# DLRM compressed interaction tower with dense top layers, forward pass

A Trainium2 kernel in raw Bass, and a series of changes to it. Each change is traced through the code, then its result is given.

The kernel walks 16 batch tiles in 4 groups of embedding dimensions, which gives 64 slots of 15 jobs each. In a slot the tensor engine broadcasts field values into the three-deep PSUM buffer `bb`, ScalarE and VectorE form squares or products in `z`, ScalarE rounds them into `zh`, and VectorE and GpSimd compute the remainders `zl`. The tensor engine then weighs both parts into `y0p` and `y1p`. VectorE accumulates the rectified results in `acc0` and `acc1`, and `finish` folds each through `tmp0` or `tmp1` into a 128-column block of `htb` or `hta`, which the top matmuls read at the end. Every order between instructions comes from hand-counted semaphores and from each engine's own queue.

## The inputs

The reference program's inputs, by name, type and shape:

~~~text
dense_ctx: float32 [2048, 16]
ids: int32 [2048, 39]
tbl_0: float32 [125000, 16]
tbl_1: float32 [1250, 16]
tbl_2: float32 [1250, 16]
tbl_3: float32 [1000, 16]
tbl_4: float32 [125000, 16]
tbl_5: float32 [1250, 16]
tbl_6: float32 [1000, 16]
tbl_7: float32 [1000, 16]
tbl_8: float32 [1000, 16]
tbl_9: float32 [12500, 16]
tbl_10: float32 [1000, 16]
tbl_11: float32 [125000, 16]
tbl_12: float32 [12500, 16]
tbl_13: float32 [12500, 16]
tbl_14: float32 [125000, 16]
tbl_15: float32 [125000, 16]
tbl_16: float32 [1000, 16]
tbl_17: float32 [12500, 16]
tbl_18: float32 [125000, 16]
tbl_19: float32 [125000, 16]
tbl_20: float32 [1250, 16]
tbl_21: float32 [1000, 16]
tbl_22: float32 [1000, 16]
tbl_23: float32 [1000, 16]
tbl_24: float32 [12500, 16]
tbl_25: float32 [12500, 16]
tbl_26: float32 [12500, 16]
tbl_27: float32 [12500, 16]
tbl_28: float32 [125000, 16]
tbl_29: float32 [1000, 16]
tbl_30: float32 [1250, 16]
tbl_31: float32 [125000, 16]
tbl_32: float32 [125000, 16]
tbl_33: float32 [1000, 16]
tbl_34: float32 [125000, 16]
tbl_35: float32 [125000, 16]
tbl_36: float32 [125000, 16]
tbl_37: float32 [125000, 16]
tbl_38: float32 [12500, 16]
W_top1: float32 [208, 512]
b_top1: float32 [512]
W_top2: float32 [512, 256]
b_top2: float32 [256]
W_top3: float32 [256, 1]
L0_rec_W0: float32 [128, 1521]
L0_rec_b0: float32 [128]
L0_rec_W1: float32 [128, 2496]
L0_rec_b1: float32 [128]
~~~

## The kernel

This version passes the check below.

~~~python
from contextlib import ExitStack
import numpy as np
import concourse.bass as bass
from concourse import mybir
F32 = mybir.dt.float32
F32R = mybir.dt.float32r
BF16 = mybir.dt.bfloat16
I32 = mybir.dt.int32
ALU = mybir.AluOpType
ACT = mybir.ActivationFunctionType
AX_X = mybir.AxisListType.X
B, F, D = 2048, 39, 16
P = 128
BT = B // P
DG = 4
G = D // DG
NT = BT * G
C = DG * P
H0 = 64
PARTS = 3
KX = PARTS * F
NPAIR = F * (F - 1) // 2
NSQ = NPAIR + F
Q_FULL = NSQ // P
Q_REST = NSQ - Q_FULL * P
NQ = Q_FULL + 1
NP1 = (F + 1) // 2
N1, N2, DENSE = 512, 256, 16
ORDER = [("q", 0), ("q", 1), ("p", 0), ("p", 1), ("p", 2), ("q", 2), ("p", 3), ("p", 4), ("q", 3),
         ("p", 5), ("p", 6), ("p", 7), ("x", 0), ("p", 8), ("p", 9)]
HEAD = [("x", 0), ("x", 1), ("q", 0), ("q", 1), ("q", 2), ("q", 3)]
J, JH = len(ORDER), len(HEAD)
LAG = 4
NB = 3
NZ = 6
assert J * G % NB == 0 and J * G % NZ == 0 and JH % NB == 0 and JH % NZ == 0
QJ = [n for n, j in enumerate(ORDER) if j[0] == "q"]
PJ = [n for n, j in enumerate(ORDER) if j[0] == "p"]
XJ = ORDER.index(("x", 0))
GATHER_AT = list(range(13))
assert len(GATHER_AT) * 3 == F
SPLIT_AT = 5
Y0_AT = QJ[-1] + LAG + 1
Y1_AT = LAG
def lo_on_pool(r, job):
    return job in ([("p", 1), ("p", 5), ("p", 8)] if r != 2 else
                   [("q", 1), ("p", 1), ("p", 3), ("q", 3), ("p", 6), ("p", 8)])
GATHER_AFTER = ("p", 8)
assert lo_on_pool(2, GATHER_AFTER)
def t_has_gathers(t):
    return not isinstance(t, int) or t < NT - 7
def lo_count(r, pool, upto=J):
    return sum(1 for j in ORDER[:upto] if j[0] != "x" and lo_on_pool(r, j) == pool)
def kind_count(kind, upto=J):
    return sum(1 for j in ORDER[:upto] if j[0] == kind)
LO_POOL = [lo_count(r, True) for r in range(G)]
LO_DVE = [lo_count(r, False) for r in range(G)]
ZJ = J - 1
ZH_ = JH - 2
def exists(t, kind):
    return not isinstance(t, int) or t < NT - {"p": 0, "q": 1, "x": 2}[kind]
def missing(t, n, kinds, chosen=lambda job: True):
    if not isinstance(t, int):
        return 0
    return sum(1 for u in range(NT - 2, t + 1) for j in ORDER[:n + 1 if u == t else J]
               if j[0] in kinds and not exists(u, j[0]) and chosen(j))
def bcast_done(t, n):
    if n < 0:
        return bcast_done(t - 1, n + J)
    return t * J + (JH + n + 1 - missing(t, n, "qx"))
def main_done(t, n):
    if n < 0:
        return main_done(t - 1, n + J)
    return t * ZJ + (ZH_ + n + 1 - kind_count("x", n + 1) - missing(t, n, "q"))
def prods_done(t, n):
    if n < 0:
        return prods_done(t - 1, n + J)
    return t * (NP1 // 2) + kind_count("p", n + 1)
hi_done = main_done
def lo_done(t, bt, r, n, pool):
    each = LO_POOL if pool else LO_DVE
    base = 0 if pool else ZH_
    lack = missing(t, n, "q", lambda job: lo_on_pool(G - 1, job) == pool)
    return bt * sum(each) + (base + sum(each[:r]) + lo_count(r, pool, n + 1) - lack)
def pair_runs():
    at, out = 0, []
    for h in range(F - 1):
        out.append((h, at))
        at += F - 1 - h
    return out
def selections():
    sel = np.zeros((F, (NQ + NP1) * P), np.float32)
    for h, at in pair_runs():
        for m in range(h + 1, F):
            sel[h, at + m - h - 1] = sel[m, at + m - h - 1] = 1
    for h in range(F):
        sel[h, NPAIR + h] = 1
    rest = sel[:, Q_FULL * P:NSQ].copy()
    sel[:, NSQ:NSQ + Q_REST] = rest
    for k in range(NP1):
        for j in range(2):
            sel[min(2 * k + j, F - 1), (NQ + k) * P + j * H0:(NQ + k) * P + (j + 1) * H0] = 1
    return np.tile(sel, (PARTS, 1))
def dlrm_cin_tower(nc, dense, ids, tables, wt1, bt1, wt2, bt2, wt3, w0, b0, w1, b1,
                   sel_d, identb_d, identf_d, out):
    with ExitStack() as ctx:
        def sb(name, shape, dt, where=ctx):
            return where.enter_context(nc.sbuf_tensor(name, shape, dt))
        def sem(name):
            return ctx.enter_context(nc.semaphore(name))
        sel = sb("sel", [KX, (NQ + NP1) * P], BF16)
        identb = sb("identb", [P, P], BF16)
        identf = sb("identf", [P, P], F32)
        idx = sb("idx", [P, F], I32)
        xg = sb("xg", [P, F, D], F32)
        res1 = sb("res1", [P, F, D], F32)
        res2 = sb("res2", [P, F, D], F32)
        xs = sb("xs", [P, PARTS, F, D], BF16)
        xt = sb("xt", [KX, 4, C], BF16)
        y2 = sb("y2", [P, 2, C], F32)
        qh = sb("qh", [P, NQ, P], F32R)
        ql = sb("ql", [P, NQ, P], F32R)
        ph = sb("ph", [P, NP1, P], F32R)
        pl = sb("pl", [P, NP1, P], F32R)
        acc0 = sb("acc0", [P, C], F32)
        acc1 = sb("acc1", [P, C], F32)
        tmp0 = sb("tmp0", [P, C // 2], F32)
        tmp1 = sb("tmp1", [P, C // 2], F32)
        bias0 = sb("bias0", [P, 1], F32)
        bias1 = sb("bias1", [P, 1], F32)
        nb0 = sb("nb0", [P, 1], F32)
        nb1 = sb("nb1", [P, 1], F32)
        db0 = sb("db0", [P, 1], F32)
        db1 = sb("db1", [P, 1], F32)
        hta = sb("hta", [P, B], F32)
        htb = sb("htb", [P, B], F32)
        wa = sb("wa", [P, N1], F32)
        wb = sb("wb", [P, N1], F32)
        w2s = sb("w2s", [P, N1 // P, N2], F32)
        w3s = sb("w3s", [P, N2 // P], F32)
        bt1s = sb("bt1s", [P, N1 // P], F32)
        bt2s = sb("bt2s", [P, N2 // P], F32)
        dn = sb("dn", [P, BT, DENSE], F32)
        h1 = sb("h1", [P, N1 // P, C], F32)
        h2 = sb("h2", [P, N2 // P, C], F32)
        ys = sb("ys", [1, B], F32)
        with ExitStack() as scratch:
            w0s = sb("w0s", [P, F * F], F32, scratch)
            w1s = sb("w1s", [P, H0 * F], F32, scratch)
            pk = sb("pk", [P, NQ * P], F32, scratch)
            rsum = sb("rsum", [P, 3, F], F32, scratch)
            pkh = sb("pkh", [P, NQ * P], F32R, scratch)
            pkl = sb("pkl", [P, NQ * P], F32R, scratch)
            w1h = sb("w1h", [P, F, H0], F32R, scratch)
            w1l = sb("w1l", [P, F, H0], F32R, scratch)
            lastp = sb("lastp", [P, 2, P], F32, scratch)
            lastq = sb("lastq", [P, 2, P], F32, scratch)
        z = sb("z", [P, NZ, 2 * C], F32)
        zh = sb("zh", [P, NZ, 2 * C], F32R)
        zl = sb("zl", [P, NZ, 2 * C], F32R)
        bb = ctx.enter_context(nc.psum_tensor("bb", [P, NB, 2 * C], F32))
        y0p = ctx.enter_context(nc.psum_tensor("y0p", [P, C], F32))
        y1p = ctx.enter_context(nc.psum_tensor("y1p", [P, C], F32))
        s_w0 = sem("s_w0")
        s_w1 = sem("s_w1")
        s_const = sem("s_const")
        s_small = sem("s_small")
        s_top = sem("s_top")
        s_ids = sem("s_ids")
        s_gather = sem("s_gather")
        s_prep = sem("s_prep")
        s_wsplit = sem("s_wsplit")
        s_turn = sem("s_turn")
        s_turned_a = sem("s_turned_a")
        s_turned_v = sem("s_turned_v")
        s_zero = sem("s_zero")
        s_bias = sem("s_bias")
        s_part = sem("s_part")
        s_res = sem("s_res")
        s_bcast = sem("s_bcast")
        s_xt = sem("s_xt")
        s_sq = sem("s_sq")
        s_prod = sem("s_prod")
        s_hi = sem("s_hi")
        s_lod = sem("s_lod")
        s_lop = sem("s_lop")
        s_main = sem("s_main")
        s_y2 = sem("s_y2")
        s_acc0 = sem("s_acc0")
        s_acc1 = sem("s_acc1")
        s_half0 = sem("s_half0")
        s_half1 = sem("s_half1")
        s_ht0 = sem("s_ht0")
        s_ht1 = sem("s_ht1")
        s_m1 = sem("s_m1")
        s_m2 = sem("s_m2")
        s_m3 = sem("s_m3")
        s_a1 = sem("s_a1")
        s_a2 = sem("s_a2")
        s_a3 = sem("s_a3")
        s_out = sem("s_out")
        w1v = w1s[:, :].rearrange("o (h m) -> o m h", h=H0)
        w0v = w0s[:, :].rearrange("o (h m) -> o h m", h=F)
        NTURN_Q = 2 * NQ
        turns = []
        for k in range(NP1 - 1):
            turns += [(w1h[:, 2 * k:2 * k + 2, :].rearrange("o m h -> o (m h)"), ph[:, k, :]), (w1l[:, 2 * k:2 * k + 2, :].rearrange("o m h -> o (m h)"), pl[:, k, :])]
        turns += [(lastp[:, 0, :], ph[:, NP1 - 1, :]), (lastp[:, 1, :], pl[:, NP1 - 1, :])]
        for c in range(NQ - 1):
            turns += [(pkh[:, c * P:(c + 1) * P], qh[:, c, :]), (pkl[:, c * P:(c + 1) * P], ql[:, c, :])]
        turns += [(lastq[:, 0, :], qh[:, NQ - 1, :]), (lastq[:, 1, :], ql[:, NQ - 1, :])]
        TG = 2 * C // P
        groups = [turns[i:i + TG] for i in range(0, len(turns), TG)]
        NG = len(groups)
        def chunks(job):
            kind, n = job
            if kind == "q":
                return [2 * n, 2 * n + 1] if n < Q_FULL // 2 else [NQ - 1]
            return [2 * n, 2 * n + 1]
        def wide(job):
            return len(chunks(job)) * C
        block = ctx.enter_context(nc.Block())
        @block.sync
        def _(sp):
            sp.dma_start(idx[:, :], ids[0:P, :]).then_inc(s_ids, 16)
            sp.dma_start(w1s[:, :], w1).then_inc(s_w1, 16)
            sp.dma_start(w0s[:, :], w0).then_inc(s_w0, 16)
            sp.dma_start(identf[:, :], identf_d).then_inc(s_const, 16)
            sp.dma_start(identb[:, :], identb_d).then_inc(s_const, 16)
            sp.dma_start(sel[:, :], sel_d).then_inc(s_const, 16)
            sp.dma_start(bias0[:, :], b0.rearrange("(p a) -> p a", a=1)).then_inc(s_small, 16)
            sp.dma_start(bias1[:, :], b1.rearrange("(p a) -> p a", a=1)).then_inc(s_small, 16)
            sp.dma_start(bt1s[:, :], bt1.rearrange("(k p) -> p k", p=P),
                         allow_slow_non_contiguous=True).then_inc(s_small, 16)
            sp.dma_start(bt2s[:, :], bt2.rearrange("(k p) -> p k", p=P),
                         allow_slow_non_contiguous=True).then_inc(s_small, 16)
            sp.dma_start(w3s[:, :], wt3.rearrange("(k p) a -> p (k a)", p=P),
                         allow_slow_non_contiguous=True).then_inc(s_small, 16)
            sp.dma_start(dn[:, :, :], dense.rearrange("(t p) n -> p t n", p=P)).then_inc(s_top, 16)
            sp.dma_start(wa[:, :], wt1[H0:H0 + P, :]).then_inc(s_top, 16)
            sp.dma_start(w2s[:, :, :], wt2.rearrange("(k p) n -> p k n", p=P)).then_inc(s_top, 16)
            sp.wait_ge(s_zero, 2)
            sp.dma_start(wb[H0:P, :], wt1[0:H0, :]).then_inc(s_top, 16)
            sp.dma_start(wb[0:DENSE, :], wt1[H0 + P:H0 + P + DENSE, :]).then_inc(s_top, 16)
            with sp.Fori(1, BT) as b:
                sp.wait_ge(s_gather, b * (16 * F))
                sp.dma_start(idx[:, :], ids[bass.ts(b, P), :]).then_inc(s_ids, 16)
            sp.wait_ge(s_a3, G)
            sp.dma_start(out.rearrange("b a -> a b"), ys[:, :]).then_inc(s_out, 16)
            sp.wait_ge(s_out, 16)
        @block.gpsimd
        def _(pool):
            def gather(f):
                pool.indirect_dma_start(xg[:, f, :], None, tables[f],
                                        bass.IndirectOffsetOnAxis(idx[:, f:f + 1], 0)).then_inc(s_gather, 16)
            def remainders(b):
                pool.wait_ge(s_part, b * 3 + 1)
                pool.tensor_tensor(res1[:, :, :], xg[:, :, :], xs[:, 0, :, :], ALU.subtract).then_inc(s_res, 1)
                pool.wait_ge(s_part, b * 3 + 2)
                pool.wait_ge(s_res, b * 2 + 1)
                pool.tensor_tensor(res2[:, :, :], res1[:, :, :], xs[:, 1, :, :], ALU.subtract).then_inc(s_res, 1)
            def slot(t, bt, r, more):
                for n, job in enumerate(ORDER):
                    if r != 2 and n in GATHER_AT and more:
                        gather((r + 1) % G * len(GATHER_AT) + GATHER_AT.index(n))
                    if r == 2 and n == SPLIT_AT and more:
                        remainders(bt + 1)
                    if job[0] != "x" and exists(t, job[0]) and lo_on_pool(r, job):
                        i = (JH + r * J + n) % NZ
                        w = wide(job)
                        if r == 2 and job == GATHER_AFTER and t_has_gathers(t):
                            pool.wait_ge(s_ids, bt * 16 + 48)
                            pool.wait_ge(s_res, bt * 2 + 4)
                        pool.wait_ge(s_hi, hi_done(t, n))
                        pool.tensor_tensor(zl[:, i, 0:w], z[:, i, 0:w], zh[:, i, 0:w].bitcast(F32),
                                           ALU.subtract).then_inc(s_lop, 1)
            pool.wait_ge(s_ids, 16)
            for f in range(F):
                gather(f)
            remainders(0)
            pool.wait_ge(s_ids, 32)
            pool.wait_ge(s_res, 2)
            for f in range(len(GATHER_AT)):
                gather(f)
            slot(0, 0, 0, True)
            with pool.Fori(0, BT - 2) as b:
                for r in (1, 2, 3):
                    slot(b * G + r, b, r, True)
                slot(b * G + G, b + 1, 0, True)
            for t in range(NT - 7, NT):
                slot(t, t // G, t % G, t < NT - 5)
        @block.scalar
        def _(act):
            def parts(b, last_turn):
                act.wait_ge(s_gather, b * (16 * F) + 16 * F)
                if last_turn is not None:
                    act.wait_ge(s_bcast, last_turn)
                act.activation(xs[:, 0, :, :], xg[:, :, :], ACT.Copy).then_inc(s_part, 1)
                act.wait_ge(s_res, b * 2 + 1)
                act.activation(xs[:, 1, :, :], res1[:, :, :], ACT.Copy).then_inc(s_part, 1)
                act.wait_ge(s_res, b * 2 + 2)
                act.activation(xs[:, 2, :, :], res2[:, :, :], ACT.Copy).then_inc(s_part, 1)
            def take_xt(i, u, ready):
                act.wait_ge(s_bcast, ready)
                act.activation(xt[:, u, :], bb[0:KX, i % NB, 0:C // 2].bitcast(BF16), ACT.Copy)\
                   .then_inc(s_xt, 1)
            def squares(i, w, ready):
                act.wait_ge(s_bcast, ready)
                act.activation(z[:, i % NZ, 0:w], bb[:, i % NB, 0:w], ACT.Square).then_inc(s_sq, 1)
                act.activation(zh[:, i % NZ, 0:w], bb[:, i % NB, 0:w], ACT.Square).then_inc(s_hi, 1)
            def hidden(t, before, u):
                act.wait_ge(s_main, before)
                act.activation(y2[0:H0, u, :], y0p[0:H0, :], ACT.Relu, bias=bias0[0:H0, :])
                act.activation(y2[H0:P, u, :], y0p[0:H0, :], ACT.Relu, bias=bias0[0:H0, :]).then_inc(s_y2, 1)
            def slot(t, bt, r, first=False):
                for n, job in enumerate(ORDER):
                    i = JH + r * J + n
                    if job[0] == "x" and exists(t, "x"):
                        take_xt(i, (r + 2) % 4, bcast_done(t, n))
                    if job[0] == "q" and exists(t, "q"):
                        act.wait_ge(s_main, ZH_ if first and n < NZ else main_done(t, n - NZ))
                        squares(i, wide(job), bcast_done(t, n))
                    if job[0] == "p":
                        w = wide(job)
                        act.wait_ge(s_prod, prods_done(t, n))
                        act.activation(zh[:, i % NZ, 0:w], z[:, i % NZ, 0:w], ACT.Copy).then_inc(s_hi, 1)
                    if r == 2 and n == SPLIT_AT and exists(t, "x"):
                        parts(bt + 1, bcast_done(t, XJ - J))
                    if n == Y0_AT and exists(t, "q"):
                        act.wait_ge(s_prod, prods_done(t, -1))
                        hidden(t, main_done(t, QJ[-1]), (r + 1) % 2)
            act.wait_ge(s_w1, 16)
            act.activation(w1h[:, :, :], w1v, ACT.Copy).then_inc(s_wsplit, 1)
            act.wait_ge(s_prep, 3)
            act.activation(pkh[:, :], pk[:, :], ACT.Copy, scale=0.5).then_inc(s_wsplit, 1)
            for g in range(0, NG, 2):
                act.wait_ge(s_turn, g + 1)
                for j, (_, dst) in enumerate(groups[g]):
                    last = act.activation(dst, bb[:, g % NB, j * P:(j + 1) * P], ACT.Copy)
                last.then_inc(s_turned_a, 1)
            parts(0, None)
            for n, job in enumerate(HEAD):
                if job[0] == "x":
                    take_xt(n, job[1], n + 1)
                else:
                    squares(n, wide(job), n + 1)
            hidden(-1, ZH_, 0)
            slot(0, 0, 0, first=True)
            with act.Fori(0, BT - 2) as b:
                for r in (1, 2, 3):
                    slot(b * G + r, b, r)
                slot(b * G + G, b + 1, 0)
            for t in range(NT - 7, NT):
                slot(t, t // G, t % G)
            for g in range(G):
                for k in range(N1 // P):
                    act.wait_ge(s_m1, g * (N1 // P) + k + 1)
                    if g and k == 0:
                        act.wait_ge(s_m2, g * (N2 // P))
                    act.activation(h1[:, k, :], bb[:, k % NB, 0:C], ACT.Relu, bias=bt1s[:, k:k + 1])\
                       .then_inc(s_a1, 1)
                for k in range(N2 // P):
                    act.wait_ge(s_m2, g * (N2 // P) + k + 1)
                    if g and k == 0:
                        act.wait_ge(s_m3, g)
                    act.activation(h2[:, k, :], bb[:, k, C:2 * C], ACT.Relu, bias=bt2s[:, k:k + 1])\
                       .then_inc(s_a2, 1)
                act.wait_ge(s_m3, g + 1)
                act.activation(ys[:, g * C:(g + 1) * C], y0p[0:1, :], ACT.Copy).then_inc(s_a3, 1)
        @block.vector
        def _(dve):
            def low(i, w, ready):
                dve.wait_ge(s_hi, ready)
                dve.tensor_tensor(zl[:, i % NZ, 0:w], z[:, i % NZ, 0:w], zh[:, i % NZ, 0:w].bitcast(F32),
                                  ALU.subtract).then_inc(s_lod, 1)
            def direct0(u, bt, r, ready):
                dve.wait_ge(s_main, ready)
                y = y0p[H0:P, :]
                if r == 0:
                    if not (isinstance(u, int) and u == 0):
                        dve.wait_ge(s_half0, bt)
                    dve.tensor_scalar(acc0[H0:P, :], y, nb0[H0:P, :], None, ALU.max).then_inc(s_acc0, 1)
                else:
                    dve.wait_ge(s_acc0, u)
                    dve.scalar_tensor_tensor(out=acc0[H0:P, :], in0=y, scalar=nb0[H0:P, :],
                                             in1=acc0[H0:P, :], op0=ALU.max, op1=ALU.add).then_inc(s_acc0, 1)
            def direct1(u, bt, r, ready):
                dve.wait_ge(s_main, ready)
                if r == 0:
                    if not (isinstance(u, int) and u == 0):
                        dve.wait_ge(s_half1, bt)
                    dve.tensor_scalar(acc1[:, :], y1p[:, :], nb1[:, :], None, ALU.max).then_inc(s_acc1, 1)
                else:
                    dve.wait_ge(s_acc1, u)
                    dve.scalar_tensor_tensor(out=acc1[:, :], in0=y1p[:, :], scalar=nb1[:, :],
                                             in1=acc1[:, :], op0=ALU.max, op1=ALU.add).then_inc(s_acc1, 1)
            def finish(bt, rows, acc, tmp, db, ht, s_acc, s_half, s_ht):
                dve.wait_ge(s_acc, bt * G + G)
                if not (isinstance(bt, int) and bt == 0):
                    dve.wait_ge(s_ht, bt)
                dve.tensor_tensor(tmp[rows, :], acc[rows, 0:C // 2], acc[rows, C // 2:C], ALU.add).then_inc(s_half, 1)
                dve.wait_ge(s_half, bt + 1)
                dve.scalar_tensor_tensor(out=ht[rows, bass.ts(bt, P)], in0=tmp[rows, 0:P], scalar=db[rows, :],
                                         in1=tmp[rows, P:2 * P], op0=ALU.add, op1=ALU.add).then_inc(s_ht, 1)
            lo, hi = slice(H0, P), slice(0, P)
            def slot(t, bt, r, first=False):
                for n, job in enumerate(ORDER):
                    i = JH + r * J + n
                    if job[0] == "p":
                        w = wide(job)
                        dve.wait_ge(s_bcast, bcast_done(t, n))
                        dve.wait_ge(s_main, ZH_ if first and n < NZ else main_done(t, n - NZ))
                        if job[1] == 0:
                            dve.wait_ge(s_y2, t + 1)
                        y = y2[:, r % 2, :]
                        for k in range(2):
                            last = dve.tensor_tensor(z[:, i % NZ, k * C:(k + 1) * C], bb[:, i % NB, k * C:(k + 1) * C],
                                                     y, ALU.mult)
                        last.then_inc(s_prod, 1)
                    if n > 0:
                        before = ORDER[n - 1]
                        if before[0] != "x" and exists(t, before[0]) and not lo_on_pool(r, before):
                            low(i - 1, wide(before), hi_done(t, n - 1))
                    if n == J - 1 and not lo_on_pool(r, job):
                        low(i, wide(job), hi_done(t, n))
                    if n == Y1_AT and not first:
                        direct1(t - 1, bt, (r - 1) % G, main_done(t, -1))
                        if r == 0:
                            finish(bt - 1, hi, acc1, tmp1, db1, hta, s_acc1, s_half1, s_ht1)
                    if n == Y0_AT and exists(t, "q"):
                        direct0(t + 1, bt + 1 if r == 3 else bt, (r + 1) % G, main_done(t, QJ[-1]))
                        if r == 2:
                            finish(bt, lo, acc0, tmp0, db0, htb, s_acc0, s_half0, s_ht0)
            dve.memset(htb[0:H0, :], 0.0).then_inc(s_zero, 1)
            dve.memset(wb[0:H0, :], 0.0).then_inc(s_zero, 1)
            dve.memset(pk[:, NSQ:NQ * P], 0.0).then_inc(s_zero, 1)
            dve.memset(lastp[:, :, :], 0.0).then_inc(s_zero, 1)
            dve.memset(lastq[:, :, :], 0.0).then_inc(s_zero, 1)
            dve.wait_ge(s_w0, 16)
            for h, at in pair_runs():
                dve.tensor_tensor(pk[:, at:at + F - 1 - h], w0v[:, h, h + 1:F], w0v[:, h + 1:F, h], ALU.add)
            dve.tensor_reduce(rsum[:, 0, :], w0v, AX_X, ALU.add)
            dve.tensor_reduce(rsum[:, 1, :], w0v.rearrange("o h m -> o m h"), AX_X, ALU.add).then_inc(s_prep, 1)
            dve.wait_ge(s_prep, 1)
            dve.tensor_tensor(rsum[:, 2, :], rsum[:, 0, :], rsum[:, 1, :], ALU.add).then_inc(s_prep, 1)
            dve.wait_ge(s_prep, 2)
            dve.scalar_tensor_tensor(out=pk[:, NPAIR:NSQ], in0=w0s[:, 0:F * F:F + 1], scalar=4.0, in1=rsum[:, 2, :],
                                     op0=ALU.mult, op1=ALU.subtract).then_inc(s_prep, 1)
            dve.wait_ge(s_wsplit, 1)
            dve.tensor_tensor(w1l[:, :, :], w1v, w1h[:, :, :].bitcast(F32), ALU.subtract).then_inc(s_prep, 1)
            dve.wait_ge(s_wsplit, 2)
            dve.wait_ge(s_prep, 4)
            dve.wait_ge(s_zero, 5)
            dve.scalar_tensor_tensor(out=pkl[:, :], in0=pk[:, :], scalar=0.5, in1=pkh[:, :].bitcast(F32),
                                     op0=ALU.mult, op1=ALU.subtract).then_inc(s_prep, 1)
            dve.wait_ge(s_prep, 5)
            wh = w1h[:, F - 1, :].bitcast(F32)
            dve.tensor_copy(lastp[:, 0, 0:H0], wh)
            dve.tensor_copy(lastp[:, 0, H0:P], w1l[:, F - 1, :].bitcast(F32))
            dve.tensor_copy(lastp[:, 1, 0:H0], wh)
            qhr, qlr = pkh[:, Q_FULL * P:NSQ].bitcast(F32), pkl[:, Q_FULL * P:NSQ].bitcast(F32)
            dve.tensor_copy(lastq[:, 0, 0:Q_REST], qhr)
            dve.tensor_copy(lastq[:, 0, Q_REST:2 * Q_REST], qlr)
            dve.tensor_copy(lastq[:, 1, 0:Q_REST], qhr).then_inc(s_prep, 1)
            dve.wait_ge(s_small, 80)
            dve.tensor_scalar(nb0[:, :], bias0[:, :], -1.0, None, ALU.mult)
            dve.tensor_scalar(nb1[:, :], bias1[:, :], -1.0, None, ALU.mult)
            dve.tensor_scalar(db0[:, :], bias0[:, :], float(D), None, ALU.mult)
            dve.tensor_scalar(db1[:, :], bias1[:, :], float(D), None, ALU.mult).then_inc(s_bias, 1)
            for g in range(1, NG, 2):
                dve.wait_ge(s_turn, g + 1)
                for j, (_, dst) in enumerate(groups[g]):
                    last = dve.tensor_copy(dst, bb[:, g % NB, j * P:(j + 1) * P])
                last.then_inc(s_turned_v, 1)
            dve.wait_ge(s_turn, NG + 1)
            dve.tensor_copy(htb[0:DENSE, 0:2 * C], bb[0:DENSE, NG % NB, :]).then_inc(s_turned_v, 1)
            dve.wait_ge(s_turn, NG + 2)
            dve.tensor_copy(htb[0:DENSE, 2 * C:4 * C], bb[0:DENSE, (NG + 1) % NB, :]).then_inc(s_turned_v, 1)
            dve.wait_ge(s_bias, 1)
            for n, job in enumerate(HEAD):
                if job[0] == "q":
                    low(n, wide(job), n - 1)
            direct0(0, 0, 0, ZH_)
            slot(0, 0, 0, first=True)
            with dve.Fori(0, BT - 2) as b:
                for r in (1, 2, 3):
                    slot(b * G + r, b, r)
                slot(b * G + G, b + 1, 0)
            for t in range(NT - 7, NT):
                slot(t, t // G, t % G)
            direct1(NT - 1, BT - 1, 3, ZH_ + NT * ZJ - 4)
            finish(BT - 1, hi, acc1, tmp1, db1, hta, s_acc1, s_half1, s_ht1)
        @block.tensor
        def _(pe):
            def turn_x(i, g):
                for d in range(DG):
                    mm = pe.transpose(bb[0:KX, i % NB, d * H0:(d + 1) * H0].bitcast(BF16),
                                      xs[:, :, :, g * DG + d].rearrange("p a f -> p (a f)"), identb[:, :])
                mm.then_inc(s_bcast, 1)
            def broadcast(i, job, u):
                base = 0 if job[0] == "q" else NQ
                for j, c in enumerate(chunks(job)):
                    mm = pe.matmul(bb[:, i % NB, j * C:(j + 1) * C], sel[:, (base + c) * P:(base + c + 1) * P],
                                   xt[:, u, :], start=True, stop=True)
                mm.then_inc(s_bcast, 1)
            def weigh(i, job):
                y, wh, wl, count = (y0p, qh, ql, NQ) if job[0] == "q" else (y1p, ph, pl, NP1)
                for j, c in enumerate(chunks(job)):
                    cols = slice(j * C, (j + 1) * C)
                    high, low = zh[:, i % NZ, cols], zl[:, i % NZ, cols]
                    if c < count - 1:
                        pe.matmul(y[:, :], wh[:, c, :], high, start=(c == 0), stop=False)
                        pe.matmul(y[:, :], wl[:, c, :], high, start=False, stop=False)
                        mm = pe.matmul(y[:, :], wh[:, c, :], low, start=False, stop=False)
                    else:
                        pe.matmul(y[:, :], wh[:, c, :], high, start=False, stop=False)
                        mm = pe.matmul(y[:, :], wl[:, c, :], low, start=False, stop=True)
                mm.then_inc(s_main, 1)
            def wait_low(t, bt, r, n):
                if lo_on_pool(r, ORDER[n]):
                    pe.wait_ge(s_lop, lo_done(t, bt, r, n, True))
                else:
                    pe.wait_ge(s_lod, lo_done(t, bt, r, n, False))
            def slot(t, bt, r, first=False):
                for n, job in enumerate(ORDER):
                    i = JH + r * J + n
                    if exists(t, job[0]):
                        m, u = (n - NB, t) if n >= NB else (n - NB + J, t - 1)
                        kind = ORDER[m][0]
                        if first and n < NB:
                            pe.wait_ge(s_hi, ZH_ + n - NB + 1)
                        elif kind == "p":
                            pe.wait_ge(s_prod, prods_done(u, m))
                        elif kind == "q" and exists(u, kind):
                            pe.wait_ge(s_hi, hi_done(u, m))
                        elif kind == "x" and exists(u, kind):
                            pe.wait_ge(s_xt, u + 3)
                        if job[0] == "x":
                            if r == 2:
                                pe.wait_ge(s_part, bt * 3 + 6)
                            turn_x(i, (r + 2) % G)
                        else:
                            if n == QJ[0]:
                                pe.wait_ge(s_xt, t + 2)
                            broadcast(i, job, (r + 1) % 4 if job[0] == "q" else r)
                    if n < LAG and first:
                        continue
                    m, u = (n - LAG, t) if n >= LAG else (n - LAG + J, t - 1)
                    old = ORDER[m]
                    if old[0] == "x" or not exists(u, old[0]):
                        continue
                    if n >= LAG:
                        wait_low(t, bt, r, m)
                    else:
                        wait_low(t - 1, bt - 1 if r == 0 else bt, (r - 1) % G, m)
                    if old == ("q", 0):
                        pe.wait_ge(s_y2, t + 1)
                        pe.wait_ge(s_acc0, t + 1)
                    if old == ("p", 0) and not first:
                        pe.wait_ge(s_acc1, t)
                    weigh(i - LAG, old)
            def wait_turned(g):
                if g >= NG:
                    pe.wait_ge(s_turned_v, NG // 2 + 1 + g - NG)
                elif g % 2 == 0:
                    pe.wait_ge(s_turned_a, g // 2 + 1)
                else:
                    pe.wait_ge(s_turned_v, g // 2 + 1)
            pe.wait_ge(s_const, 48)
            for g, group in enumerate(groups):
                if g == 0:
                    pe.wait_ge(s_prep, 4)
                if g == 2 * (NP1 - 1) // TG:
                    pe.wait_ge(s_prep, 6)
                if g >= NB:
                    wait_turned(g - NB)
                for j, (src, _) in enumerate(group):
                    src = src if src.dtype == F32 else src.bitcast(F32)
                    mm = pe.transpose(bb[:, g % NB, j * P:(j + 1) * P], src, identf[:, :])
                mm.then_inc(s_turn, 1)
            pe.wait_ge(s_top, 80)
            for g in (NG, NG + 1):
                wait_turned(g - NB)
                for j in range(TG):
                    mm = pe.transpose(bb[0:DENSE, g % NB, j * P:(j + 1) * P], dn[:, (g - NG) * TG + j, :], identf[:, :])
                mm.then_inc(s_turn, 1)
            for g in range(NG + 2 - NB, NG + 2):
                wait_turned(g)
            pe.wait_ge(s_part, 3)
            for n, job in enumerate(HEAD):
                if n == 2:
                    pe.wait_ge(s_xt, 1)
                if n == 3 or n == 4:
                    pe.wait_ge(s_xt, n - 2)
                if n == 5:
                    pe.wait_ge(s_hi, 1)
                if job[0] == "x":
                    turn_x(n, job[1])
                else:
                    broadcast(n, job, 0)
            for n, job in enumerate(HEAD):
                if job[0] == "q":
                    pe.wait_ge(s_lod, n - 1)
                    weigh(n, job)
            slot(0, 0, 0, first=True)
            with pe.Fori(0, BT - 2) as b:
                for r in (1, 2, 3):
                    slot(b * G + r, b, r)
                slot(b * G + G, b + 1, 0)
            for t in range(NT - 7, NT):
                slot(t, t // G, t % G)
            for n in range(J - LAG, J):
                if ORDER[n][0] == "p":
                    wait_low(NT - 1, BT - 1, G - 1, n)
                    weigh(JH + 3 * J + n, ORDER[n])
            pe.wait_ge(s_ht0, BT)
            pe.wait_ge(s_ht1, BT)
            for g in range(G):
                cols = slice(g * C, (g + 1) * C)
                for k in range(N1 // P):
                    if k == NB:
                        pe.wait_ge(s_a1, g * (N1 // P) + 1)
                    elif g:
                        pe.wait_ge(s_a1, g * (N1 // P))
                    pe.matmul(bb[:, k % NB, 0:C], wa[:, k * P:(k + 1) * P], hta[:, cols], start=True, stop=False)
                    pe.matmul(bb[:, k % NB, 0:C], wb[:, k * P:(k + 1) * P], htb[:, cols], start=False, stop=True)\
                      .then_inc(s_m1, 1)
                for k in range(N2 // P):
                    pe.wait_ge(s_a1, (g + 1) * (N1 // P))
                    if g:
                        pe.wait_ge(s_a2, g * (N2 // P))
                    for c in range(N1 // P):
                        mm = pe.matmul(bb[:, k, C:2 * C], w2s[:, c, k * P:(k + 1) * P], h1[:, c, :],
                                       start=(c == 0), stop=(c == N1 // P - 1))
                    mm.then_inc(s_m2, 1)
                pe.wait_ge(s_a2, (g + 1) * (N2 // P))
                if g:
                    pe.wait_ge(s_a3, g)
                for c in range(N2 // P):
                    mm = pe.matmul(y0p[0:1, :], w3s[:, c:c + 1], h2[:, c, :], start=(c == 0), stop=(c == N2 // P - 1))
                mm.then_inc(s_m3, 1)
def kernel(**inputs):
    import concourse.bacc as bacc
    import ml_dtypes
    from concourse.bass_utils import run_bass_kernel_spmd
    nc = bacc.Bacc("TRN2", target_bir_lowering=False, num_devices=1)
    arrays = {}
    def given(name, a):
        a = np.ascontiguousarray(a)
        arrays[f"in_{name}"] = a
        return nc.dram_tensor(f"in_{name}", a.shape, mybir.dt.from_np(a.dtype), kind="ExternalInput").ap()
    aps = {name: given(name, inputs[name]) for name in inputs}
    sel = given("selections", selections().astype(ml_dtypes.bfloat16))
    identb = given("identity_bf16", np.eye(P, dtype=ml_dtypes.bfloat16))
    identf = given("identity_f32", np.eye(P, dtype=np.float32))
    out = nc.dram_tensor("out_0", (B, 1), F32, kind="ExternalOutput").ap()
    dlrm_cin_tower(nc, aps["dense_ctx"], aps["ids"], [aps[f"tbl_{f}"] for f in range(F)],
                   aps["W_top1"], aps["b_top1"], aps["W_top2"], aps["b_top2"], aps["W_top3"],
                   aps["L0_rec_W0"], aps["L0_rec_b0"], aps["L0_rec_W1"], aps["L0_rec_b1"],
                   sel, identb, identf, out)
    r = run_bass_kernel_spmd(nc, [arrays], core_ids=[0])
    return r.results[0]["out_0"]
~~~

## The check

Each version is built for the chip and then run in the instruction-level simulator with its race detector on. The run must end, and the outputs must be finite and agree with the reference within bounds. A version can fail by a data race (a PSUM bank conflict among them), a semaphore race, a deadlock, NaN or inf, wrong values, a read of memory that it has not written, or a refusal by the build. The simulator fills memory that was never written with NaN and refuses most reads of bytes that still belong to an earlier tile.

## Change 1, to the kernel above

~~~diff
--- before.py
+++ after.py
@@ -388,7 +388,7 @@
                 dve.wait_ge(s_main, ready)
                 if r == 0:
                     if not (isinstance(u, int) and u == 0):
-                        dve.wait_ge(s_half1, bt)
+                        dve.wait_ge(s_half1, bt + 1)
                     dve.tensor_scalar(acc1[:, :], y1p[:, :], nb1[:, :], None, ALU.max).then_inc(s_acc1, 1)
                 else:
                     dve.wait_ge(s_acc1, u)
@@ -396,10 +396,9 @@
                                              in1=acc1[:, :], op0=ALU.max, op1=ALU.add).then_inc(s_acc1, 1)
             def finish(bt, rows, acc, tmp, db, ht, s_acc, s_half, s_ht):
                 dve.wait_ge(s_acc, bt * G + G)
-                if not (isinstance(bt, int) and bt == 0):
-                    dve.wait_ge(s_ht, bt)
+                dve.wait_ge(s_ht, bt + 1)
                 dve.tensor_tensor(tmp[rows, :], acc[rows, 0:C // 2], acc[rows, C // 2:C], ALU.add).then_inc(s_half, 1)
-                dve.wait_ge(s_half, bt + 1)
+                dve.wait_ge(s_half, bt + 2)
                 dve.scalar_tensor_tensor(out=ht[rows, bass.ts(bt, P)], in0=tmp[rows, 0:P], scalar=db[rows, :],
                                          in1=tmp[rows, P:2 * P], op0=ALU.add, op1=ALU.add).then_inc(s_ht, 1)
             lo, hi = slice(H0, P), slice(0, P)
@@ -463,9 +462,11 @@
             dve.tensor_copy(lastq[:, 0, Q_REST:2 * Q_REST], qlr)
             dve.tensor_copy(lastq[:, 1, 0:Q_REST], qhr).then_inc(s_prep, 1)
             dve.wait_ge(s_small, 80)
-            dve.tensor_scalar(nb0[:, :], bias0[:, :], -1.0, None, ALU.mult)
-            dve.tensor_scalar(nb1[:, :], bias1[:, :], -1.0, None, ALU.mult)
-            dve.tensor_scalar(db0[:, :], bias0[:, :], float(D), None, ALU.mult)
+            dve.tensor_scalar(nb0[:, :], bias0[:, :], -1.0, None, ALU.mult).then_inc(s_half0, 1)
+            dve.tensor_scalar(nb1[:, :], bias1[:, :], -1.0, None, ALU.mult).then_inc(s_half1, 1)
+            dve.tensor_scalar(db0[:, :], bias0[:, :], float(D), None, ALU.mult).then_inc(s_ht0, 1)
+            dve.wait_ge(s_small, 80)
+            dve.memset(tmp0[:, :], 0.0).then_inc(s_ht1, 1)
             dve.tensor_scalar(db1[:, :], bias1[:, :], float(D), None, ALU.mult).then_inc(s_bias, 1)
             for g in range(1, NG, 2):
                 dve.wait_ge(s_turn, g + 1)
@@ -613,8 +614,8 @@
                 if ORDER[n][0] == "p":
                     wait_low(NT - 1, BT - 1, G - 1, n)
                     weigh(JH + 3 * J + n, ORDER[n])
-            pe.wait_ge(s_ht0, BT)
-            pe.wait_ge(s_ht1, BT)
+            pe.wait_ge(s_ht0, BT + 1)
+            pe.wait_ge(s_ht1, BT + 1)
             for g in range(G):
                 cols = slice(g * C, (g + 1) * C)
                 for k in range(N1 // P):
~~~

This change adds one setup increment each to `s_half0`, `s_half1`, `s_ht0` and `s_ht1`, plus a `memset` of `tmp0`, and raises by one the waits on them in `direct1`, `finish` and the tensor engine's tail. Two things are to be checked: whether `direct0` overwrites `acc0` only after `finish` has read it, and whether the `memset` of `tmp0` is complete before `finish` writes `tmp0`.

In slot `r == 2` VectorE issues `finish` on `acc0`; the overwrite by `direct0` for the next tile comes in slot `r == 3`. For tile 5, `dve.wait_ge(s_half0, bt)` asks for 5, which the `nb0` increment and the sums of tiles 0 to 3 already supply. Ahead of it on the same queue stands `dve.wait_ge(s_half, bt + 2)` in tile 4's `finish`, asking for 6: one setup increment and five sums. The PSUM page of the Trainium skill calls VectorE's queue strict FIFO, so `direct0` cannot pass that wait, and 6 includes the `tensor_tensor` that read `acc0`.

The `memset` of `tmp0` increments `s_ht1`, while the first `finish` on `tmp0` waits for `s_ht0`, which `db0` feeds. Behind the `memset` in the FIFO stands `db1`, whose `s_bias` increment is awaited by `dve.wait_ge(s_bias, 1)` before any slot. That increment stands for the earlier operations, as it already did for `nb0`, so `finish` writes afterwards.

The tail's `BT + 1` is 17, one setup increment and sixteen `finish` writes on each semaphore.

Verdict: it passes the check.

Result: the version passed the check.

## Change 2, on top of change 1

~~~diff
--- before.py
+++ after.py
@@ -378,7 +378,7 @@
                 y = y0p[H0:P, :]
                 if r == 0:
                     if not (isinstance(u, int) and u == 0):
-                        dve.wait_ge(s_half0, bt)
+                        dve.wait_ge(s_half0, bt + 1)
                     dve.tensor_scalar(acc0[H0:P, :], y, nb0[H0:P, :], None, ALU.max).then_inc(s_acc0, 1)
                 else:
                     dve.wait_ge(s_acc0, u)
@@ -614,8 +614,8 @@
                 if ORDER[n][0] == "p":
                     wait_low(NT - 1, BT - 1, G - 1, n)
                     weigh(JH + 3 * J + n, ORDER[n])
-            pe.wait_ge(s_ht0, BT + 1)
-            pe.wait_ge(s_ht1, BT + 1)
+            pe.wait_ge(s_ht0, BT)
+            pe.wait_ge(s_ht1, BT)
             for g in range(G):
                 cols = slice(g * C, (g + 1) * C)
                 for k in range(N1 // P):
~~~

This change raises the `s_half0` wait in `direct0` to `bt + 1` and sets the tensor engine's waits on `s_ht0` and `s_ht1` to `BT`. Two things are to be checked: whether the `s_half0` count that `direct0` awaits is reached at every batch tile, and whether the last `finish` writes to `hta` and `htb` are complete before the top matmuls read them.

`s_half0` receives one increment from `nb0` and one from each `finish` on `acc0`. Before `direct0` starts tile `bt` in slot `r == 3`, the `finish` calls of tiles 0 to `bt - 1` stand ahead of it on VectorE. With the `nb0` increment they give `1 + bt`, exactly the awaited count; at tile 15 that is 16. The wait is reachable and includes the last read of `acc0`.

At the tail, `pe.wait_ge(s_ht1, BT)` asks for 16. The setup `memset` supplies one, so the `finish` writes of tiles 0 to 14 supply the other fifteen. The write of tile 15 into `hta` columns 1920 to 2047 would be the seventeenth increment. The tensor engine's last wait on VectorE before the two tail waits is `wait_low` for `("p", 9)`. In VectorE's order that `low` precedes the final `direct1` and `finish`, so it covers tile 15's `htb` write from slot 62 but not its `hta` write.

In the top loop, `g = 3` reads `hta` columns 1536 to 2047. The `s_a1` wait before it counts ScalarE work in the top loop that waits only on tensor engine semaphores, so nothing orders that read after VectorE's write.

Verdict: it fails with a data race.

Result: the version failed with a data race.

~~~text
RaceCondition: Single-core race (core 0)
READ(hta) without proper synchronization with prior op WRITE(hta) which is DVE instruction #2214, but this READ is only synchronized with DVE instructions through #2211.
Prior Instruction I-2648 : DVE TensorScalarPtr wait:S[s_half1]>=17 out=[dt.float32@hta_set+1920:[[2048, 128], [1, 128]]] in=[dt.float32@tmp1_set:[[256, 128], [1, 128]], dt.float32@db1_set:[[1, 128], [1, 1]], dt.float32@tmp1_set+128:[[256, 128], [1, 128]]] op0=AluOpType.add reverse0=False op1=AluOpType.add reverse1=False apply_transpose=False is_tensor_scalar_addr=False is_scalar_tensor_tensor=True is_tensor_tensor_scan=False negate_second_output=False  update:S[s_ht1]++1
[cut]
~~~

## Change 3, on top of change 1

~~~diff
--- before.py
+++ after.py
@@ -378,7 +378,7 @@
                 y = y0p[H0:P, :]
                 if r == 0:
                     if not (isinstance(u, int) and u == 0):
-                        dve.wait_ge(s_half0, bt)
+                        dve.wait_ge(s_half0, bt + 1)
                     dve.tensor_scalar(acc0[H0:P, :], y, nb0[H0:P, :], None, ALU.max).then_inc(s_acc0, 1)
                 else:
                     dve.wait_ge(s_acc0, u)
~~~

This change raises the `s_half0` wait in `direct0` from `bt` to `bt + 1` for the first group of each batch tile after the first. Two things are to be checked: whether `s_half0` can reach `bt + 1` before `direct0` waits for it, and whether that count means `finish` has read the previous tile's sum from `acc0`.

`s_half0` has two sources: the setup `tensor_scalar` into `nb0`, which adds one, and the `tensor_tensor` of each `finish` on `acc0`, which adds one per tile. `finish` for tile `bt - 1` is issued in its slot `r == 2`, and `direct0` for tile `bt` in the following slot `r == 3`. Tile 1 therefore waits for 2 against one setup increment and one sum, and tile 15 for 16 against one and fifteen. The `finish` ahead needs `s_acc0` at `4 * bt`, supplied by `direct0` calls already issued, and `s_ht0` at `bt`, supplied by `db0` and the earlier tiles' writes. None of these stands behind the raised wait, so it is always reached.

The sum reads both halves of `acc0` in one instruction, and its attached increment fires on completion. With one setup increment and one per tile, a count of `bt + 1` cannot be reached without the sum of tile `bt - 1`. When the `tensor_scalar` in `direct0` rewrites `acc0`, the old contents have been read.

Verdict: it passes the check.

Result: the version passed the check.

## Change 4, on top of change 3

~~~diff
--- before.py
+++ after.py
@@ -388,7 +388,7 @@
                 dve.wait_ge(s_main, ready)
                 if r == 0:
                     if not (isinstance(u, int) and u == 0):
-                        dve.wait_ge(s_half1, bt + 1)
+                        dve.wait_ge(s_half1, bt)
                     dve.tensor_scalar(acc1[:, :], y1p[:, :], nb1[:, :], None, ALU.max).then_inc(s_acc1, 1)
                 else:
                     dve.wait_ge(s_acc1, u)
~~~

This change lowers the `s_half1` wait in `direct1` from `bt + 1` to `bt`, leaving the setup increment of `s_half1` in place. Two things are to be checked: whether `finish` has read all of `acc1` before `direct1` overwrites it for the next batch tile, and whether the `s_half1` wait inside `finish` covers its own write of `tmp1`.

`acc1` is read by `finish(bt - 1, hi, ...)` in slot `r == 0`, and `direct1` restarts it in slot `r == 1`. The lowered wait asks `s_half1` for `bt`. For tile 5 that is 5, met by the `nb1` increment and the sums of tiles 0 to 3, so this line does not cover tile 4's sum. Tile 4's `finish` stands ahead on the same queue and contains `dve.wait_ge(s_half, bt + 2)`, which asks for 6: one setup increment and five sums. VectorE's queue is strict FIFO, so the restart of `acc1` is held behind that wait, and the fifth sum has read both halves of `acc1` by then. For tile 0 there is no earlier sum to protect.

Inside `finish` for tile `bt`, `s_half1` holds `1 + bt` before the new `tensor_tensor` into `tmp1` completes. The wait for `bt + 2` is met only by that instruction's own increment; at tile 15 it asks for 17, one plus sixteen. The `scalar_tensor_tensor` therefore reads a complete `tmp1`.

Verdict: it passes the check.

Result: the version passed the check.

## Change 5, on top of change 3

~~~diff
--- before.py
+++ after.py
@@ -396,9 +396,10 @@
                                              in1=acc1[:, :], op0=ALU.max, op1=ALU.add).then_inc(s_acc1, 1)
             def finish(bt, rows, acc, tmp, db, ht, s_acc, s_half, s_ht):
                 dve.wait_ge(s_acc, bt * G + G)
-                dve.wait_ge(s_ht, bt + 1)
+                if not (isinstance(bt, int) and bt == 0):
+                    dve.wait_ge(s_ht, bt)
                 dve.tensor_tensor(tmp[rows, :], acc[rows, 0:C // 2], acc[rows, C // 2:C], ALU.add).then_inc(s_half, 1)
-                dve.wait_ge(s_half, bt + 2)
+                dve.wait_ge(s_half, bt + 1)
                 dve.scalar_tensor_tensor(out=ht[rows, bass.ts(bt, P)], in0=tmp[rows, 0:P], scalar=db[rows, :],
                                          in1=tmp[rows, P:2 * P], op0=ALU.add, op1=ALU.add).then_inc(s_ht, 1)
             lo, hi = slice(H0, P), slice(0, P)
~~~

This change lowers two waits in `finish` by one, to `bt` on `s_ht` and `bt + 1` on `s_half`, and skips the former when `bt` is the integer 0. Two things are to be checked: whether the previous `finish` has read `tmp` before it is rewritten, and whether the new sum in `tmp` is complete before `scalar_tensor_tensor` reads it.

The lowered `s_ht` wait asks for `bt`, which one setup increment and the writes of tiles 0 to `bt - 2` already supply, so it no longer covers the previous `finish`. The line before it, `dve.wait_ge(s_acc, bt * G + G)`, does. On `acc0` the four accumulations of tile `bt` are issued after the previous `finish`, and VectorE's queue is strict FIFO, so their completion leaves the earlier read of `tmp` behind. That place holds.

The `s_half` wait now asks for `bt + 1`. Take the first `finish`, on `tmp0` in tile 0. The setup operation on `nb0` has already set `s_half0` to 1, and the wait asks for 1. It passes before the `tensor_tensor` into `tmp0` has added its own increment. In every later tile the setup increment and the earlier sums likewise total `bt + 1` beforehand.

The `scalar_tensor_tensor` follows directly and reads `tmp0`. The VectorE page of the Trainium skill says that the pipeline drain does not make a read after a write on this engine safe, so the read of `tmp0` is unordered with its write.

Verdict: it fails with a data race.

Result: the version failed with a data race.

~~~text
RaceCondition: Single-core race (core 0)
READ(tmp0) without proper synchronization with prior op WRITE(tmp0) which is DVE instruction #184, but this READ is only synchronized with DVE instructions through #183.
Prior Instruction I-1892 : DVE TensorTensor wait:S[s_ht0]>=R[DVE_DVE___fori_1647_i_snap_1650] out=[dt.float32@tmp0_set+16384:[[256, 64], [1, 256]]] in=[dt.float32@acc0_set+32768:[[512, 64], [1, 256]], dt.float32@acc0_set+33024:[[512, 64], [1, 256]]] op=AluOpType.add  update:S[s_half0]++1
[cut]
~~~

## Change 6, to the kernel above

~~~diff
--- before.py
+++ after.py
@@ -463,9 +463,11 @@
             dve.tensor_copy(lastq[:, 0, Q_REST:2 * Q_REST], qlr)
             dve.tensor_copy(lastq[:, 1, 0:Q_REST], qhr).then_inc(s_prep, 1)
             dve.wait_ge(s_small, 80)
-            dve.tensor_scalar(nb0[:, :], bias0[:, :], -1.0, None, ALU.mult)
-            dve.tensor_scalar(nb1[:, :], bias1[:, :], -1.0, None, ALU.mult)
-            dve.tensor_scalar(db0[:, :], bias0[:, :], float(D), None, ALU.mult)
+            dve.tensor_scalar(nb0[:, :], bias0[:, :], -1.0, None, ALU.mult).then_inc(s_half0, 1)
+            dve.tensor_scalar(nb1[:, :], bias1[:, :], -1.0, None, ALU.mult).then_inc(s_half1, 1)
+            dve.tensor_scalar(db0[:, :], bias0[:, :], float(D), None, ALU.mult).then_inc(s_ht0, 1)
+            dve.wait_ge(s_small, 80)
+            dve.memset(tmp0[:, :], 0.0).then_inc(s_ht1, 1)
             dve.tensor_scalar(db1[:, :], bias1[:, :], float(D), None, ALU.mult).then_inc(s_bias, 1)
             for g in range(1, NG, 2):
                 dve.wait_ge(s_turn, g + 1)
~~~

This change adds one setup increment each to `s_half0`, `s_half1`, `s_ht0` and `s_ht1`, plus a `memset` of `tmp0`, and leaves every later wait threshold as it was. Two things are to be checked: whether the `s_half` wait in `finish` covers the write of `tmp` it precedes, and whether the tensor engine's waits for `BT` cover the last writes to `hta` and `htb`.

In `finish`, the `tensor_tensor` writes `tmp` and adds one to `s_half`, and `dve.wait_ge(s_half, bt + 1)` stands before the `scalar_tensor_tensor` that reads `tmp`. The setup operation on `nb0` now adds one to `s_half0` as well. At tile 0 the wait asks for 1, which that operation has already supplied, so it passes while the write of `tmp0` may be in flight. At tile `bt` the setup increment and `bt` earlier sums again make `bt + 1` without the new one. The VectorE page of the Trainium skill says that the pipeline drain does not make a same-engine read after write safe, and no semaphore is effective here.

The tensor engine's `pe.wait_ge(s_ht1, BT)` asks for 16: one from the `memset` and fifteen from the writes of tiles 0 to 14. Tile 15's write into `hta` is left out, which is a second fault. Its `htb` write precedes the final `low` that `wait_low` awaits, so that one is covered.

The first fault is met first, because the `finish` on `tmp0` runs in slot 2, long before the top matmuls.

Verdict: it fails with a data race.

Result: the version failed with a data race.

~~~text
RaceCondition: Single-core race (core 0)
READ(tmp0) without proper synchronization with prior op WRITE(tmp0) which is DVE instruction #184, but this READ is only synchronized with DVE instructions through #183.
Prior Instruction I-1890 : DVE TensorTensor wait:S[s_ht0]>=R[DVE_DVE___fori_1647_i_snap_1650] out=[dt.float32@tmp0_set+16384:[[256, 64], [1, 256]]] in=[dt.float32@acc0_set+32768:[[512, 64], [1, 256]], dt.float32@acc0_set+33024:[[512, 64], [1, 256]]] op=AluOpType.add  update:S[s_half0]++1
[cut]
~~~
